# A change to a kernel

A Trainium2 kernel in raw Bass. Each change is traced through the code before it is run; then its result is given, and at the end why.

## The inputs

From the reference program:

~~~python
kernel_name = 'mk_xattn_ffn_d1_seqx_r4_6b7252'
~~~

The reference program's inputs, by name, type and shape:

~~~text
x: float32 [2, 512, 1024]
ctx_4096: float32 [2, 1024, 1024]
L0_xattn_x1_scale: float32 [1]
L0_xattn_x1_zp: float32 [1]
L0_xattn_x2_scale: float32 [1]
L0_xattn_x2_zp: float32 [1]
L0_ffn_gate_w: float32 [8, 1024]
L0_ffn_base_w: float32 [1024, 1024]
L0_ffn_base_b: float32 [1024]
L0_ffn_lora_A: float32 [8, 16, 1024]
L0_ffn_lora_B: float32 [8, 1024, 16]
~~~

## The kernel

This version passes the check below. Parts that the changes do not touch are left out, as marked.

~~~python
from contextlib import ExitStack
import concourse.bass as bass
from concourse import mybir
F32 = mybir.dt.float32
F32R = mybir.dt.float32r
F16 = mybir.dt.float16
I16 = mybir.dt.int16
U16 = mybir.dt.uint16
U32 = mybir.dt.uint32
ALU = mybir.AluOpType
ACT = mybir.ActivationFunctionType
P = 128
HALF = 512
CENTRE = 128.0
QMAX = 255.0
EPS = 1e-5
# ... lines 17 to 24 stand in the diff
    TILES = NB * S // P
    TPB = S // P
    KT = D // P
    CT = S2 // P
    AG = ag_t.shape[1] // KT
    ER = b_t.shape[0]
    E = AG - ER
    R = ER // E
    assert ER == P and D == 2 * HALF and CT == KT and TPB == RING and TILES == 2 * TPB
    x_d = x.rearrange("b (t p) d -> (b t) p d", p=P)
# ... lines 35 to 38 left out
    def sb(name, shape, dt, at=None):
        size = mybir.dt.size(dt)
        for n in shape[1:]:
            size *= n
        where = place[0] if at is None else at
        if at is None:
            place[0] += (size + 31) // 32 * 32
        return nc.alloc_sbuf_tensor_at(name, shape, dt, offset=where)
    with ExitStack() as stack:
        def psum(name, shape, dt=F32):
            return stack.enter_context(nc.psum_tensor(name, shape, dt))
        def sem(name):
            return stack.enter_context(nc.semaphore(name))
        x_sb = sb("x_sb", [P, TILES, D], F32)
        ring = sb("ring", [P, RING, D], F32)
        c2 = sb("c2", [P, CT, D], F16)
        w_hi = sb("w_hi", [P, KT, D], F32R)
        w_at = place[0]
        w_lo = sb("w_lo", [P, KT, D], F32R)
        w_raw = sb("w_raw", [P, KT, D], F32, at=w_at)
        ag = sb("ag", [P, KT, 2, AG], F32R)
        b_hi = sb("b_hi", [P, D], F32R)
        b_at = place[0]
        b_lo = sb("b_lo", [P, D], F32R)
        b_raw = sb("b_raw", [P, D], F32, at=b_at)
        y = sb("y", [P, D], F32)
        yt_at = place[0]
# ... lines 66 to 77 stand in the diff
        ones = sb("ones", [P, P], F16)
        iota = sb("iota", [P, E], F32)
        low_w = sb("low_w", [P, ER], F32)
        lt_hi = sb("lt_hi", [P, P], F32R)
        lt_lo = sb("lt_lo", [P, P], F32R)
        q_in = sb("q_in", [P, 4], F32)
# ... lines 84 to 98 stand in the diff
        low_g = sb("low_g", [P, AG], F32)
        top = sb("top", [P, 8], F32)
        top_i = sb("top_i", [P, 8], U32)
# ... lines 102 to 106 left out
        ps_even = [psum(f"ps_even{h}", [P, HALF]) for h in range(2)]
        ps_odd = [psum(f"ps_odd{h}", [P, HALF]) for h in range(2)]
        ps_att = [psum(f"ps_att{h}", [P, HALF]) for h in range(2)]
        ps_t = psum("ps_t", [P, HALF])
# ... lines 111 to 121 stand in the diff
        w_in = [sem(f"w_in{k}") for k in range(KT)]
# ... lines 123 to 139 stand in the diff
        rowsum_ready = sem("rowsum_ready")
        rowfix_ready = sem("rowfix_ready")
        cact_ready = sem("cact_ready")
        cpool_ready = sem("cpool_ready")
        c2_ready = sem("c2_ready")
# ... lines 145 to 156 stand in the diff
        ag_hi_ready = sem("ag_hi_ready")
# ... lines 158 to 164 stand in the diff
        top_ready = sem("top_ready")
        ex_ready = sem("ex_ready")
# ... lines 167 to 169 left out
        ltlo_ready = sem("ltlo_ready")
        ffn_half = sem("ffn_half")
        ffn_done = sem("ffn_done")
        out_ready = sem("out_ready")
        ss, ssd1, ssd2, ssdd = (q_ss[:, i:i + 1] for i in range(4))
# ... lines 175 to 177 left out
        def context_landed(eng, k):
            if k < TPB:
                eng.wait_ge(spare_in[k], 16)
            else:
                eng.wait_ge(ring_in[k % RING], 16 * (k // RING))
        def context_scaled(eng, k):
            if k in POOL_SCALED:
# ... lines 185 to 195 stand in the diff
        @block.sync
        def _(sp):
# ... lines 198 to 203 stand in the diff
                    sp.dma_start(context_raw(k), ctx_d[k]).then_inc(spare_in[k], 16)
                    return
# ... lines 206 to 221 stand in the diff
                load_context(k)
            for t in range(TILES):
                for h in range(2):
                    cols = slice(h * HALF, (h + 1) * HALF)
                    sp.wait_ge(out_ready, 2 * t + h + 1)
                    sp.dma_start(out_d[t][:, cols], x_sb[:, t, cols]).then_inc(stored, 16)
            sp.wait_ge(stored, 32 * TILES)
        @block.gpsimd
        def _(pool):
            steps = [0]
            def chain(ins):
# ... lines 233 to 243 stand in the diff
                pool.memset(iota[:, e:e + 1], float(e)).then_inc(consts, 1)
            def scale_context(k):
                pool.wait_ge(q_ready, 1)
                context_landed(pool, k)
                if k >= QSLOTS:
                    pool.wait_ge(c2_ready, k - QSLOTS + 1)
                pool.tensor_scalar(qc[:, k % QSLOTS, :], context_raw(k), q_rec[:, 2:3], q_in[:, 3:4],
# ... lines 251 to 307 stand in the diff
                if k >= QSLOTS:
# ... lines 309 to 314 stand in the diff
                    act.wait_ge(att_done, t - 3)
                act.activation(c1t[:, t % 4].rearrange("p k m -> p (k m)"), ps_th, ACT.Copy,
                               bias=-CENTRE).then_inc(c1t_ready, 1)
            def zero_point_row(t):
                act.wait_ge(c1_ready, t + 1)
                act.activation(junk[:, :], c1[:, t % 4, :], ACT.Copy, bias=-CENTRE,
                               accum_out=rowsum[:, t:t + 1]).then_inc(rowsum_ready, 1)
                if t == 0:
                    act.wait_ge(ss_ready, 1)
                act.wait_ge(rowsum_ready, t + 1)
                act.mul(rowfix[:, t:t + 1], rowsum[:, t:t + 1], ssd2).then_inc(rowfix_ready, 1)
            def zero_point_columns(b):
                act.wait_ge(colsum_psum, b + 1)
# ... lines 328 to 337 stand in the diff
                act.activation(w_hi[:, k, :], w_raw[:, k, :], ACT.Copy).then_inc(whi_ready, 1)
            def split_b_hi():
                act.wait_ge(b_in, 16)
                act.activation(b_hi[:, :], b_raw[:, :], ACT.Copy).then_inc(bhi_ready, 1)
            def split_ag_hi():
                act.wait_ge(ag_in, 16)
                act.activation(ag[:, :, 0, :], ag_raw[:, :].rearrange("p (k n) -> p k n", k=KT),
                               ACT.Copy).then_inc(ag_hi_ready, 1)
            def split_y_hi(t, g):
                act.wait_ge(yt_psum, 2 * t + g + 1)
                if t >= 2:
                    act.wait_ge(ffn_done, t - 1)
                act.activation(yt[:, t % 2, 0, 4 * g:4 * g + 4, :].rearrange("p k m -> p (k m)"), y_bank(t, g)[:, :],
                               ACT.Copy).then_inc(yhi_ready, 1)
            def exp_gate(t):
                act.wait_ge(top_ready, t + 1)
                act.activation(ex[:, :], top[:, 0:1], ACT.Exp, bias=top[:, 1:2], scale=-1.0).then_inc(ex_ready, 1)
            def split_low_hi(t):
                act.wait_ge(lowt_psum, t + 1)
                if t >= 1:
                    act.wait_ge(ffn_done, t)
# ... lines 359 to 427 stand in the diff
            def chain(ins):
# ... lines 429 to 438 stand in the diff
                dve.tensor_scalar(ssdd, ssd1, q_d[:, 3:4], float(S2), ALU.mult, ALU.mult).then_inc(ss_ready, 1)
# ... lines 440 to 473 stand in the diff
                    dve.wait_ge(att_done, TPB)
                dve.tensor_scalar(c2[:, k % CT, :], qc[:, k % QSLOTS, :], QMAX, -CENTRE,
                                  ALU.min, ALU.add).then_inc(c2_ready, 1)
            def add_attention(t):
# ... lines 478 to 493 stand in the diff
                    dve.wait_ge(yt_psum, 2 * t)
                dve.tensor_scalar(y[:, :], x_sb[:, t, :], mv[:, 1, t, 0:1], rstd[:, 1, t:t + 1],
                                  ALU.subtract, ALU.mult).then_inc(y_ready, 1)
            def split_y_lo(t, g):
                dve.wait_ge(yhi_ready, 2 * t + g + 1)
                ks = slice(4 * g, 4 * g + 4)
                dve.tensor_tensor(yt[:, t % 2, 1, ks, :].rearrange("p k m -> p (k m)"), y_bank(t, g)[:, :],
                                  yt[:, t % 2, 0, ks, :].rearrange("p k m -> p (k m)").bitcast(F32),
                                  ALU.subtract).then_inc(ylo_ready, 1)
            def split_w_lo(k):
# ... lines 504 to 509 stand in the diff
                                  ag[:, :, 0, :].bitcast(F32), ALU.subtract).then_inc(ag_ready, 1)
            def top_logits(t):
                dve.wait_ge(ag_done, t + 1)
                chain(dve.tensor_copy(low_g[:, :], ps_g[:, 0:AG]))
                chain(dve.tensor_tensor(low_g[:, :], low_g[:, :], ps_g[:, AG:2 * AG], ALU.add))
                dve.max(top[:, :], low_g[:, ER:AG]).then_inc(top_ready, 1)
            def weigh_low(t):
                dve.wait_ge(top_ready, t + 1)
# ... lines 518 to 520 left out
                dve.reciprocal(w0[:, :], den[:, :]).then_inc(dve_step, 1)
# ... lines 522 to 528 left out
                dve.scalar_tensor_tensor(out=low_w[:, :].rearrange("p (e r) -> p e r", e=E),
                                         in0=low_g[:, 0:ER].rearrange("p (e r) -> p e r", e=E), scalar=w0[:, :],
                                         in1=hot[:, 1, :].unsqueeze(2).broadcast_to([P, E, R]),
                                         op0=ALU.mult, op1=ALU.mult).then_inc(loww_ready, 1)
            def split_low_lo(t):
# ... lines 534 to 540 stand in the diff
                    cols = slice(h * HALF, (h + 1) * HALF)
# ... lines 542 to 620 stand in the diff
            t_bank_free = [None]
            def wait_t_bank():
                if t_bank_free[0] is not None:
                    pe.wait_ge(*t_bank_free[0])
            def transpose_c1(t):
                wait_t_bank()
                pe.wait_ge(c1_ready, t + 1)
                for k in range(KT):
                    ins = pe.transpose(ps_th[:, k * P:(k + 1) * P], c1[:, t % 4, k * P:(k + 1) * P], ident_h[:, :])
                ins.then_inc(c1t_psum, 1)
                t_bank_free[0] = (c1t_ready, t + 1)
            def transpose_y(t, g):
# ... lines 633 to 635 left out
                for k in range(4 * g, 4 * g + 4):
                    ins = pe.transpose(y_bank(t, g)[:, (k % 4) * P:(k % 4 + 1) * P], y[:, k * P:(k + 1) * P], ident_f[:, :])
                ins.then_inc(yt_psum, 1)
                if y_bank(t, g) is ps_t:
                    t_bank_free[0] = (ylo_ready, 2 * t + g + 1)
            def attention(t, k):
                pe.wait_ge(c2_ready, CT * (t // TPB) + k + 1)
# ... lines 643 to 654 stand in the diff
                                    start=(k == 0), stop=(k == CT - 1))
                if k == CT - 1:
                    ins.then_inc(att_done, 1)
            def column_sums_first(k):
                pe.wait_ge(c2_ready, k + 1)
                for h in range(2):
                    ins = pe.matmul(ps_even[h][:, :], ones[:, :], c2[:, k, h * HALF:(h + 1) * HALF],
                                    start=(k == 0), stop=(k == CT - 1))
                if k == CT - 1:
# ... lines 664 to 672 stand in the diff
                if t == 0:
# ... lines 674 to 680 stand in the diff
                    h, l = rows_of(0, t, k), rows_of(1, t, k)
                    if k == KT - 1:
                        pe.matmul(ps_g[:, 0:AG], l, ag[:, k, 0, :], start=False, stop=False)
                    ins = pe.matmul(ps_g[:, 0:2 * AG], h, ag[:, k, :, :].rearrange("p a n -> p (a n)"),
                                    start=(k == 0), stop=(k == KT - 1))
                    if k < KT - 1:
                        pe.matmul(ps_g[:, 0:AG], l, ag[:, k, 0, :], start=False, stop=False)
                ins.then_inc(ag_done, 1)
            def base(t, k, part, w, halves=(0, 1), start=False):
                for h in halves:
                    pe.matmul(ffn_bank[t % 2][h][:, :], rows_of(part, t, k), w[:, k, h * HALF:(h + 1) * HALF],
                              start=start, stop=False)
            def bank_free(t):
# ... lines 694 to 702 stand in the diff
            def lora(t, h):
                if h == 0:
                    pe.wait_ge(ltlo_ready, t + 1)
                    if t == 0:
                        pe.wait_ge(blo_ready, 1)
                cols = slice(h * HALF, (h + 1) * HALF)
                bank = ffn_bank[t % 2][h][:, :]
                pe.matmul(bank, lt_hi[:, :], b_hi[:, cols], start=False, stop=False)
# ... lines 711 to 717 stand in the diff
                attention(0, k)
            transpose_c1(1)
# ... lines 720 to 774 stand in the diff
            t = TILES - 1
            low_and_gate(t)
            bank_free(t)
            for k in range(KT):
                base(t, k, 0, w_hi, halves=(0,), start=(k == 0))
                base(t, k, 0, w_lo, halves=(0,))
# ... lines 781 to 816 left out
~~~

## The check

Each version is built for the chip and then run in the instruction-level simulator with its race detector on. The run must end, and the outputs must be finite and agree with the reference within bounds. A version can fail by a data race, a semaphore race, a deadlock, NaN or inf, wrong values, a read of memory that it has not written, or a refusal by the build. The simulator fills memory that was never written with NaN and refuses most reads of bytes that still belong to an earlier tile.

## Change 1, to the kernel above

~~~diff
--- before.py
+++ after.py
@@ -17,8 +17,9 @@
 SCALING = 2.0
 RING = 4
 QSLOTS = 3
-POOL_SCALED = (0, 3, 5, 7)
-POOL_WEIGHTS = (0, 1, 2)
+POOL_SCALED = (2, 5)
+ACT_X = (1, 2, 3)
+WARM_UP = 20
 def xattn_ffn(nc, x, ctx, scales, w_t, ag_t, b_t, base_b, out):
     NB, S, D = x.shape
     S2 = ctx.shape[1]
@@ -66,12 +67,11 @@
         yt = sb("yt", [P, 2, 2, KT, P], F32R)
         ag_raw = sb("ag_raw", [P, KT * AG], F32, at=yt_at + 2 * KT * P * 4)
         qc = sb("qc", [P, QSLOTS, D], U16)
-        qx = sb("qx", [P, D], I16)
+        qx = sb("qx", [P, 2, D], I16)
         c1 = sb("c1", [P, 4, D], F16)
         c1t = sb("c1t", [P, 4, KT, P], F16)
         junk = sb("junk", [P, D], F16)
         zfix = sb("zfix", [P, D], F32)
-        bias = sb("bias", [P, D], F32)
         csum = sb("csum", [P, D], F16)
         ident_f = sb("ident_f", [P, P], F32)
         ident_h = sb("ident_h", [P, P], F16)
@@ -84,15 +84,14 @@
         q_rec = sb("q_rec", [P, 4], F32)
         q_d = sb("q_d", [P, 4], F32)
         q_ss = sb("q_ss", [P, 4], F32)
-        eps = sb("eps", [P, 1], F32)
         stats = sb("stats", [P, 2, 2, 6], F32)
         mv = sb("mv", [P, 2, TILES, 2], F32)
-        ln_v = sb("ln_v", [P, 2, TILES], F32)
         r0 = sb("r0", [P, 2, TILES], F32)
         r_v = sb("r_v", [P, 2, TILES], F32)
         r_h = sb("r_h", [P, 2, TILES], F32)
         rstd = sb("rstd", [P, 2, TILES], F32)
         qa = sb("qa", [P, TILES], F32)
+        qn = sb("qn", [P, TILES], F32)
         qb = sb("qb", [P, TILES], F32)
         rowsum = sb("rowsum", [P, TILES], F32)
         rowfix = sb("rowfix", [P, TILES], F32)
@@ -111,11 +110,12 @@
         ps_g = psum("ps_g", [P, HALF])
         ffn_bank = [ps_odd, ps_even]
         def att_bank(t):
-            return ps_odd if t == 1 else ps_even if t == 3 else ps_att
+            return ps_odd if t == 1 else ps_even if t == 2 else ps_att
         def y_bank(t, g):
             return ps_g if (t, g) == (0, 1) else ps_t
         ps_th = ps_t[:, :].bitcast(F16)
         low_t = ps_g[:, HALF - P:HALF]
+        x0_rest = sem("x0_rest")
         x_in = [sem(f"x_in{t}") for t in range(TILES)]
         spare_in = [sem(f"spare_in{k}") for k in range(TPB)]
         ring_in = [sem(f"ring_in{r}") for r in range(RING)]
@@ -123,17 +123,14 @@
         ag_in = sem("ag_in")
         b_in = sem("b_in")
         q_loaded = sem("q_loaded")
-        bias_in = sem("bias_in")
         stored = sem("stored")
         consts = sem("consts")
         q_ready = sem("q_ready")
         ss_ready = sem("ss_ready")
         dve_step = sem("dve_step")
         pool_step = sem("pool_step")
-        var_ready = [sem(f"var_ready{i}") for i in range(2)]
-        logv_ready = [sem(f"logv_ready{i}") for i in range(2)]
-        r0_ready = [sem(f"r0_ready{i}") for i in range(2)]
-        qx_ready = sem("qx_ready")
+        qb_ready = sem("qb_ready")
+        qx_ready = [sem(f"qx_ready{t}") for t in range(TILES)]
         c1_ready = sem("c1_ready")
         c1t_psum = sem("c1t_psum")
         c1t_ready = sem("c1t_ready")
@@ -145,12 +142,12 @@
         csum_ready = sem("csum_ready")
         colsum_psum = sem("colsum_psum")
         zfix_ready = sem("zfix_ready")
-        zadd_ready = sem("zadd_ready")
+        zfix_added = {t: sem(f"zfix_added{t}") for t in range(2, TILES)}
         x1_first = sem("x1_first")
         att_done = sem("att_done")
         att_taken = sem("att_taken")
         y_ready = sem("y_ready")
-        xb_ready = sem("xb_ready")
+        bias_added = [sem(f"bias_added{t}") for t in range(TILES)]
         yt_psum = sem("yt_psum")
         yhi_ready = sem("yhi_ready")
         ylo_ready = sem("ylo_ready")
@@ -158,7 +155,6 @@
         ag_ready = sem("ag_ready")
         whi_ready = sem("whi_ready")
         wlo_ready = sem("wlo_ready")
-        wlop_ready = sem("wlop_ready")
         bhi_ready = sem("bhi_ready")
         blo_ready = sem("blo_ready")
         ag_done = sem("ag_done")
@@ -185,11 +181,6 @@
                 eng.wait_ge(cpool_ready, POOL_SCALED.index(k) + 1)
             else:
                 eng.wait_ge(cact_ready, act_scaled.index(k) + 1)
-        def weight_low(eng, k):
-            if k in POOL_WEIGHTS:
-                eng.wait_ge(wlop_ready, POOL_WEIGHTS.index(k) + 1)
-            else:
-                eng.wait_ge(wlo_ready, sum(j not in POOL_WEIGHTS for j in range(k + 1)))
         def rows_of(part, t, k):
             return yt[:, t % 2, part, k, :]
         block = stack.enter_context(nc.Block())
@@ -198,6 +189,14 @@
             def load_x(t):
                 if t >= TPB:
                     context_scaled(sp, t - TPB)
+                if t == 0:
+                    for h in range(2):
+                        cols = slice(h * HALF, (h + 1) * HALF)
+                        sp.dma_start(x_sb[:, 0, cols], x_d[0][:, cols]).then_inc(x_in[0] if h == 0 else x0_rest, 16)
+                    return
+                if t == TPB:
+                    for i in range(2, TPB):
+                        sp.wait_ge(zfix_added[i], 16)
                 sp.dma_start(x_sb[:, t, :], x_d[t]).then_inc(x_in[t], 16)
             def load_context(k):
                 if k < TPB:
@@ -206,16 +205,21 @@
                 if k >= 2 * RING:
                     context_scaled(sp, k - RING)
                 sp.dma_start(context_raw(k), ctx_d[k]).then_inc(ring_in[k % RING], 16)
-            for t in range(TPB):
-                load_x(t)
-                load_context(t)
-            for k in range(TPB, CT):
+            load_x(0)
+            load_context(0)
+            load_x(1)
+            load_context(1)
+            load_context(2)
+            load_x(2)
+            load_context(3)
+            load_context(4)
+            load_x(3)
+            for k in range(5, CT):
                 load_context(k)
             sp.dma_start(ag_raw[:, :], ag_t).then_inc(ag_in, 16)
             for k in range(KT):
                 sp.dma_start(w_raw[:, k, :], w_d[k]).then_inc(w_in[k], 16)
             sp.dma_start(b_raw[:, :], b_t).then_inc(b_in, 16)
-            sp.dma_start(bias[:, :], base_b.rearrange("(a d) -> a d", a=1).broadcast_to([P, D])).then_inc(bias_in, 16)
             for t in range(TPB, TILES):
                 load_x(t)
             for k in range(CT, 2 * CT):
@@ -233,11 +237,10 @@
                 steps[0] += 1
                 ins.then_inc(pool_step, 1)
                 pool.wait_ge(pool_step, steps[0])
-            pool.memset(eps[:, :], EPS).then_inc(consts, 1)
             chain(pool.memset(ident_f[:, :], 0.0))
             pool.affine_select(out=ident_f[:, :], in_=ident_f[:, :], compare_op=ALU.not_equal, fill=1.0, base=0,
                                pattern=[[-1, P]], channel_multiplier=1).then_inc(consts, 1)
-            pool.wait_ge(consts, 2)
+            pool.wait_ge(consts, 1)
             pool.tensor_copy(ident_h[:, :], ident_f[:, :]).then_inc(consts, 1)
             pool.memset(ones[:, :], 1.0).then_inc(consts, 1)
             for e in range(E):
@@ -251,57 +254,25 @@
                                    ALU.mult, ALU.add).then_inc(cpool_ready, 1)
             def add_zfix(t):
                 pool.wait_ge(zfix_ready, 2 * (t // TPB) + 2)
-                pool.wait_ge(qx_ready, t + 1)
-                pool.tensor_tensor(x_sb[:, t, :], x_sb[:, t, :], zfix[:, :], ALU.add).then_inc(zadd_ready, 1)
+                pool.wait_ge(qx_ready[t], 1)
+                pool.dma_start(x_sb[:, t, :], zfix[:, :], accum_op=ALU.add).then_inc(zfix_added[t], 16)
             def add_bias(t):
-                if t == 0:
-                    pool.wait_ge(bias_in, 16)
                 pool.wait_ge(y_ready, t + 1)
-                pool.tensor_tensor(x_sb[:, t, :], x_sb[:, t, :], bias[:, :], ALU.add).then_inc(xb_ready, 1)
-            def sum_context(k):
-                a = c2[:, 0, :] if k == 1 else csum[:, :]
-                if k > 1:
-                    pool.wait_ge(csum_ready, k - 1)
-                pool.wait_ge(c2_ready, CT + k + 1)
-                pool.tensor_tensor(csum[:, :], a, c2[:, k, :], ALU.add).then_inc(csum_ready, 1)
-            def split_w_lo(k):
-                pool.wait_ge(whi_ready, k + 1)
-                pool.tensor_tensor(w_lo[:, k, :], w_raw[:, k, :], w_hi[:, k, :].bitcast(F32),
-                                   ALU.subtract).then_inc(wlop_ready, 1)
-            def split_b_lo():
-                pool.wait_ge(bhi_ready, 1)
-                pool.tensor_tensor(b_lo[:, :], b_raw[:, :], b_hi[:, :].bitcast(F32),
-                                   ALU.subtract).then_inc(blo_ready, 1)
+                pool.dma_start(x_sb[:, t, :], base_b.rearrange("(a d) -> a d", a=1).broadcast_to([P, D]),
+                               accum_op=ALU.add).then_inc(bias_added[t], 16)
             for k in POOL_SCALED:
                 scale_context(k)
-            pool.wait_ge(x1_first, 1)
-            add_zfix(1)
-            pool.wait_ge(ag_ready, 1)
-            for k in POOL_WEIGHTS:
-                split_w_lo(k)
+            pool.tensor_scalar(iota[:, 0:1], iota[:, 1:2], EPS, -0.5, ALU.add, ALU.pow).then_inc(consts, 1)
             add_zfix(2)
             add_zfix(3)
-            split_b_lo()
-            add_bias(0)
-            add_bias(1)
-            for k in range(1, 6):
-                sum_context(k)
-            add_bias(2)
-            for k in range(6, CT):
-                sum_context(k)
+            for t in range(TPB - 1):
+                add_bias(t)
             for t in range(TPB, TILES):
                 add_zfix(t)
                 add_bias(t - 1)
             add_bias(TILES - 1)
         @block.scalar
         def _(act):
-            def first_guess(ln, t):
-                act.wait_ge(var_ready[ln], t + 1)
-                act.activation(ln_v[:, ln, t:t + 1], mv[:, ln, t, 1:2], ACT.Ln,
-                               bias=eps[:, :]).then_inc(logv_ready[ln], 1)
-                act.wait_ge(logv_ready[ln], t + 1)
-                act.activation(r0[:, ln, t:t + 1], ln_v[:, ln, t:t + 1], ACT.Exp,
-                               scale=-0.5).then_inc(r0_ready[ln], 1)
             def scale_context(k):
                 act.wait_ge(q_ready, 1)
                 context_landed(act, k)
@@ -309,6 +280,12 @@
                     act.wait_ge(c2_ready, k - QSLOTS + 1)
                 act.activation(qc[:, k % QSLOTS, :], context_raw(k), ACT.Relu, bias=q_in[:, 3:4],
                                scale=q_rec[:, 2:3]).then_inc(cact_ready, 1)
+            def scale_x(t):
+                act.wait_ge(qb_ready, t + 1)
+                if t >= 2:
+                    act.wait_ge(c1_ready, t - 1)
+                act.activation(qx[:, t % 2, :], x_sb[:, t, :], ACT.Relu, bias=qb[:, t:t + 1],
+                               scale=qa[:, t:t + 1]).then_inc(qx_ready[t], 1)
             def take_c1t(t):
                 act.wait_ge(c1t_psum, t + 1)
                 if t >= 4:
@@ -328,10 +305,11 @@
                 if b == 0:
                     act.wait_ge(ss_ready, 1)
                 else:
-                    act.wait_ge(zadd_ready, TPB - 1)
+                    act.wait_ge(x1_first, 2)
+                    for t in range(2, TPB):
+                        act.wait_ge(zfix_added[t], 16)
                 for h in range(2):
-                    bank = ps_even[h] if b == 0 else ps_att[h]
-                    act.activation(zfix[:, h * HALF:(h + 1) * HALF], bank[:, :], ACT.Identity, bias=ssdd,
+                    act.activation(zfix[:, h * HALF:(h + 1) * HALF], ps_even[h][:, :], ACT.Identity, bias=ssdd,
                                    scale=ssd1).then_inc(zfix_ready, 1)
             def split_w_hi(k):
                 act.wait_ge(w_in[k], 16)
@@ -359,69 +337,67 @@
                 act.activation(lt_hi[:, :], low_t, ACT.Copy).then_inc(lthi_ready, 1)
             act.dma_start(q_in[:, :], scales.rearrange("(a b) -> a b", a=1).broadcast_to([P, 4])).then_inc(q_loaded, 16)
             act.preload_act_table_set("natural_log_exp_and_others")
-            act.wait_ge(consts, 1)
-            first_guess(0, 0)
+            scale_context(0)
             scale_context(1)
             take_c1t(0)
-            first_guess(0, 1)
-            scale_context(2)
+            scale_x(1)
+            scale_context(3)
             take_c1t(1)
-            first_guess(0, 2)
             scale_context(4)
+            scale_x(2)
             scale_context(6)
             take_c1t(2)
-            first_guess(0, 3)
+            scale_context(7)
+            scale_x(3)
             zero_point_columns(0)
             take_c1t(3)
             split_ag_hi()
             split_w_hi(0)
-            first_guess(1, 0)
             split_w_hi(1)
             split_y_hi(0, 0)
             split_y_hi(0, 1)
-            for k in range(2, 5):
+            for k in range(2, KT):
                 split_w_hi(k)
-            first_guess(1, 1)
-            for k in range(5, KT):
-                split_w_hi(k)
+            exp_gate(0)
+            split_y_hi(1, 0)
+            split_y_hi(1, 1)
             split_b_hi()
-            for t in range(TILES):
-                if t + 1 > TPB - 1 and t + 1 < TILES:
-                    first_guess(1, t + 1)
+            zero_point_row(0)
+            split_low_hi(0)
+            exp_gate(1)
+            scale_context(CT)
+            scale_context(CT + 1)
+            zero_point_row(1)
+            split_y_hi(2, 0)
+            scale_context(CT + 2)
+            split_y_hi(2, 1)
+            split_low_hi(1)
+            scale_x(4)
+            zero_point_row(2)
+            scale_context(CT + 3)
+            zero_point_row(3)
+            scale_context(CT + 4)
+            scale_context(CT + 5)
+            for t in range(2, TILES):
+                if t == 2:
+                    scale_context(CT + 6)
                 exp_gate(t)
-                if t == 1 or t == 2:
-                    first_guess(1, t + 1)
-                if t == 0:
-                    zero_point_row(0)
-                    zero_point_row(1)
-                    scale_context(CT)
-                if t == 1:
-                    scale_context(CT + 3)
-                    scale_context(CT + 4)
+                if t <= TPB + 1:
+                    take_c1t(t + 2)
                 if t + 1 < TILES:
                     split_y_hi(t + 1, 0)
-                if 1 <= t <= TPB:
-                    first_guess(0, t + TPB - 1)
-                if t == 1:
-                    scale_context(CT + 5)
-                if t == 0:
-                    scale_context(CT + 1)
-                if t + 1 < TILES:
                     split_y_hi(t + 1, 1)
                 if t == 2:
+                    scale_context(CT + 7)
+                split_low_hi(t)
+                if t == 2:
                     zero_point_columns(1)
-                split_low_hi(t)
-                if 2 <= t <= TPB + 1:
-                    take_c1t(t + 2)
-                if 1 <= t <= TPB:
+                if t <= TPB:
+                    scale_x(t + TPB - 1)
+                if t == 2:
+                    zero_point_row(TPB)
+                if t <= TPB:
                     zero_point_row(t + TPB - 1)
-                if t == 0:
-                    zero_point_row(2)
-                    zero_point_row(3)
-                    scale_context(CT + 2)
-                if t == 1:
-                    scale_context(CT + 6)
-                    scale_context(CT + 7)
         @block.vector
         def _(dve):
             steps = [0]
@@ -429,10 +405,12 @@
                 steps[0] += 1
                 ins.then_inc(dve_step, 1)
                 dve.wait_ge(dve_step, steps[0])
+            def quant_reciprocals():
+                dve.wait_ge(q_loaded, 16)
+                chain(dve.reciprocal(q_rec[:, :], q_in[:, :]))
+                dve.tensor_scalar(q_d[:, :], q_in[:, :], -1.0, CENTRE, ALU.mult, ALU.add).then_inc(q_ready, 1)
             def quant_constants():
-                dve.wait_ge(q_loaded, 16)
-                dve.reciprocal(q_rec[:, :], q_in[:, :]).then_inc(q_ready, 1)
-                chain(dve.tensor_scalar(q_d[:, :], q_in[:, :], -1.0, CENTRE, ALU.mult, ALU.add))
+                dve.wait_ge(q_ready, 1)
                 chain(dve.tensor_scalar(ss, q_in[:, 0:1], q_in[:, 2:3], None, ALU.mult))
                 chain(dve.tensor_scalar(ssd1, ss, q_d[:, 1:2], None, ALU.mult))
                 chain(dve.tensor_scalar(ssd2, ss, q_d[:, 3:4], None, ALU.mult))
@@ -440,34 +418,44 @@
             def variance(ln, t):
                 if ln == 0:
                     dve.wait_ge(x_in[t], 16)
-                elif t == 0:
-                    dve.wait_ge(x1_first, 1)
+                elif t < 2:
+                    dve.wait_ge(x1_first, t + 1)
                 else:
                     dve.wait_ge(att_taken, 2 * t + 2)
                 dve.bn_stats(stats[:, ln, 0, :], x_sb[:, t, 0:HALF]).then_inc(dve_step, 1)
                 steps[0] += 1
+                if ln == 0 and t == 0:
+                    dve.wait_ge(x0_rest, 16)
                 chain(dve.bn_stats(stats[:, ln, 1, :], x_sb[:, t, HALF:D]))
-                dve.bn_aggr(mv[:, ln, t, :], stats[:, ln, :, :].rearrange("p a b -> p (a b)")).then_inc(var_ready[ln], 1)
+                chain(dve.bn_aggr(mv[:, ln, t, :], stats[:, ln, :, :].rearrange("p a b -> p (a b)")))
             def sharpen(ln, t):
                 g = r0[:, ln, t:t + 1]
-                dve.wait_ge(r0_ready[ln], t + 1)
                 chain(dve.tensor_scalar(r_v[:, ln, t:t + 1], mv[:, ln, t, 1:2], EPS, g, ALU.add, ALU.mult))
                 chain(dve.tensor_scalar(r_h[:, ln, t:t + 1], r_v[:, ln, t:t + 1], g, -0.5, ALU.mult, ALU.mult))
                 chain(dve.tensor_scalar(rstd[:, ln, t:t + 1], r_h[:, ln, t:t + 1], 1.5, g, ALU.add, ALU.mult))
-            def quantise_x(t):
+            def x_constants(t):
                 sharpen(0, t)
                 if t == 0:
                     dve.wait_ge(q_ready, 1)
-                chain(dve.tensor_scalar(qa[:, t:t + 1], rstd[:, 0, t:t + 1], q_rec[:, 0:1], None, ALU.mult))
-                chain(dve.tensor_scalar(qb[:, t:t + 1], mv[:, 0, t, 0:1], qa[:, t:t + 1], q_in[:, 1:2],
-                                        ALU.mult, ALU.subtract))
-                dve.tensor_scalar(qx[:, :], x_sb[:, t, :], qa[:, t:t + 1], qb[:, t:t + 1],
-                                  ALU.mult, ALU.subtract).then_inc(qx_ready, 1)
-                dve.wait_ge(qx_ready, t + 1)
+                chain(dve.tensor_scalar(qn[:, t:t + 1], rstd[:, 0, t:t + 1], q_rec[:, 0:1], -1.0, ALU.mult, ALU.mult))
+                dve.tensor_scalar(qa[:, t:t + 1], rstd[:, 0, t:t + 1], q_rec[:, 0:1], None,
+                                  ALU.mult).then_inc(dve_step, 1)
+                steps[0] += 1
+                dve.tensor_scalar(qb[:, t:t + 1], mv[:, 0, t, 0:1], qn[:, t:t + 1], q_in[:, 1:2],
+                                  ALU.mult, ALU.add).then_inc(qb_ready, 1)
+            def scale_x(t):
+                dve.wait_ge(qb_ready, t + 1)
+                dve.wait_ge(dve_step, steps[0])
+                if t >= 2:
+                    dve.wait_ge(c1_ready, t - 1)
+                dve.tensor_scalar(qx[:, t % 2, :], x_sb[:, t, :], qa[:, t:t + 1], qb[:, t:t + 1],
+                                  ALU.mult, ALU.add).then_inc(qx_ready[t], 1)
+            def cut_x(t):
+                dve.wait_ge(qx_ready[t], 1)
                 if t >= 4:
                     dve.wait_ge(c1t_psum, t - 3)
                     dve.wait_ge(rowsum_ready, t - 3)
-                dve.tensor_scalar(c1[:, t % 4, :], qx[:, :], 0.0, QMAX, ALU.max, ALU.min).then_inc(c1_ready, 1)
+                dve.tensor_scalar(c1[:, t % 4, :], qx[:, t % 2, :], 0.0, QMAX, ALU.max, ALU.min).then_inc(c1_ready, 1)
             def cut_context(k):
                 context_scaled(dve, k)
                 if k >= CT:
@@ -478,16 +466,22 @@
                 dve.wait_ge(att_done, t + 1)
                 if t == 0:
                     dve.wait_ge(ss_ready, 1)
-                else:
-                    dve.wait_ge(zadd_ready, t)
+                elif t > 1:
+                    dve.wait_ge(zfix_added[t], 16)
                 for h in range(2):
                     cols = slice(h * HALF, (h + 1) * HALF)
                     dve.scalar_tensor_tensor(out=x_sb[:, t, cols], in0=att_bank(t)[h][:, :], scalar=ss,
                                              in1=x_sb[:, t, cols], op0=ALU.mult, op1=ALU.add).then_inc(att_taken, 1)
-            def add_zfix_first():
+            def add_zfix(t):
                 dve.wait_ge(zfix_ready, 2)
-                dve.wait_ge(att_taken, 2)
-                dve.tensor_tensor(x_sb[:, 0, :], x_sb[:, 0, :], zfix[:, :], ALU.add).then_inc(x1_first, 1)
+                dve.wait_ge(att_taken, 2 * t + 2)
+                dve.tensor_tensor(x_sb[:, t, :], x_sb[:, t, :], zfix[:, :], ALU.add).then_inc(x1_first, 1)
+            def sum_context(k):
+                a = c2[:, 0, :] if k == 1 else csum[:, :]
+                if k > 1:
+                    dve.wait_ge(csum_ready, k - 1)
+                dve.wait_ge(c2_ready, CT + k + 1)
+                dve.tensor_tensor(csum[:, :], a, c2[:, k, :], ALU.add).then_inc(csum_ready, 1)
             def normalise_x1(t):
                 sharpen(1, t)
                 if t >= 1:
@@ -504,6 +498,10 @@
                 dve.wait_ge(whi_ready, k + 1)
                 dve.tensor_tensor(w_lo[:, k, :], w_raw[:, k, :], w_hi[:, k, :].bitcast(F32),
                                   ALU.subtract).then_inc(wlo_ready, 1)
+            def split_b_lo():
+                dve.wait_ge(bhi_ready, 1)
+                dve.tensor_tensor(b_lo[:, :], b_raw[:, :], b_hi[:, :].bitcast(F32),
+                                  ALU.subtract).then_inc(blo_ready, 1)
             def split_ag_lo():
                 dve.wait_ge(ag_hi_ready, 1)
                 dve.tensor_tensor(ag[:, :, 1, :], ag_raw[:, :].rearrange("p (k n) -> p k n", k=KT),
@@ -534,7 +532,7 @@
                 dve.wait_ge(lthi_ready, t + 1)
                 dve.tensor_tensor(lt_lo[:, :], low_t, lt_hi[:, :].bitcast(F32), ALU.subtract).then_inc(ltlo_ready, 1)
             def finish_tile(t):
-                dve.wait_ge(xb_ready, t + 1)
+                dve.wait_ge(bias_added[t], 16)
                 dve.wait_ge(rowfix_ready, t + 1)
                 for h in range(2):
                     dve.wait_ge(ffn_done if h else ffn_half, t + 1)
@@ -542,79 +540,111 @@
                     dve.scalar_tensor_tensor(out=x_sb[:, t, cols], in0=ffn_bank[t % 2][h][:, :],
                                              scalar=rowfix[:, t:t + 1], in1=x_sb[:, t, cols],
                                              op0=ALU.add, op1=ALU.add).then_inc(out_ready, 1)
-            quant_constants()
             variance(0, 0)
-            quantise_x(0)
+            quant_reciprocals()
+            x_constants(0)
+            scale_x(0)
+            cut_x(0)
             cut_context(0)
             variance(0, 1)
+            x_constants(1)
             cut_context(1)
-            quantise_x(1)
             variance(0, 2)
             cut_context(2)
-            quantise_x(2)
+            cut_x(1)
+            x_constants(2)
             cut_context(3)
             variance(0, 3)
             cut_context(4)
-            quantise_x(3)
+            cut_x(2)
+            x_constants(3)
             cut_context(5)
             cut_context(6)
+            cut_x(3)
             cut_context(7)
+            quant_constants()
             add_attention(0)
-            add_zfix_first()
+            add_zfix(0)
             variance(1, 0)
             normalise_x1(0)
             split_ag_lo()
+            add_attention(1)
+            add_zfix(1)
             split_y_lo(0, 0)
             split_y_lo(0, 1)
-            add_attention(1)
             variance(1, 1)
+            normalise_x1(1)
+            add_attention(2)
+            top_logits(0)
+            split_w_lo(0)
+            weigh_low(0)
+            split_w_lo(1)
+            split_y_lo(1, 0)
+            split_w_lo(2)
+            split_y_lo(1, 1)
+            variance(1, 2)
+            normalise_x1(2)
             split_w_lo(3)
-            normalise_x1(1)
+            top_logits(1)
             split_w_lo(4)
+            split_low_lo(0)
             split_w_lo(5)
-            for t in range(TILES):
-                if TPB - 1 <= t < TILES - 1:
+            weigh_low(1)
+            split_w_lo(6)
+            split_w_lo(7)
+            split_b_lo()
+            cut_context(CT)
+            cut_context(CT + 1)
+            sum_context(1)
+            finish_tile(0)
+            split_y_lo(2, 0)
+            variance(0, 4)
+            split_y_lo(2, 1)
+            split_low_lo(1)
+            x_constants(4)
+            add_attention(3)
+            variance(1, 3)
+            cut_x(4)
+            normalise_x1(3)
+            cut_context(CT + 2)
+            sum_context(2)
+            top_logits(2)
+            cut_context(CT + 3)
+            sum_context(3)
+            weigh_low(2)
+            cut_context(CT + 4)
+            sum_context(4)
+            finish_tile(1)
+            split_y_lo(3, 0)
+            cut_context(CT + 5)
+            sum_context(5)
+            split_y_lo(3, 1)
+            cut_context(CT + 6)
+            sum_context(6)
+            split_low_lo(2)
+            cut_context(CT + 7)
+            sum_context(7)
+            variance(0, 5)
+            x_constants(5)
+            cut_x(5)
+            for t in range(3, TILES):
+                if t + 1 < TILES:
                     add_attention(t + 1)
                     variance(1, t + 1)
                 top_logits(t)
-                if t == 0:
-                    split_w_lo(6)
-                    split_w_lo(7)
-                if 1 <= t < TPB - 1:
-                    variance(1, t + 1)
-                    if t == 1:
-                        cut_context(CT)
-                if TPB - 1 <= t < TILES - 1:
+                if t + 1 < TILES:
                     normalise_x1(t + 1)
                 weigh_low(t)
-                if 1 <= t < TPB - 1:
-                    normalise_x1(t + 1)
-                if t == 1:
-                    cut_context(CT + 1)
-                    cut_context(CT + 2)
                 if t + 1 < TILES:
                     split_y_lo(t + 1, 0)
-                if t == 0:
-                    add_attention(2)
-                if t >= 1:
-                    finish_tile(t - 1)
-                if t == 1:
-                    cut_context(CT + 3)
-                    cut_context(CT + 4)
-                if 1 <= t <= TPB:
-                    variance(0, t + TPB - 1)
+                finish_tile(t - 1)
                 if t + 1 < TILES:
                     split_y_lo(t + 1, 1)
-                if t == 1:
-                    cut_context(CT + 5)
                 split_low_lo(t)
-                if t == 0:
-                    add_attention(3)
-                if 1 <= t <= TPB:
-                    quantise_x(t + TPB - 1)
-                if t == 1:
-                    cut_context(CT + 6)
-                    cut_context(CT + 7)
+                if t <= TPB:
+                    variance(0, t + TPB - 1)
+                    x_constants(t + TPB - 1)
+                    cut_x(t + TPB - 1)
             finish_tile(TILES - 1)
         @block.tensor
         def _(pe):
@@ -643,12 +673,10 @@
                 if k == 0:
                     pe.wait_ge(c1t_ready, t + 1)
                     if t == 2:
+                        pe.wait_ge(zfix_ready, 2)
+                    if t == 3:
                         pe.wait_ge(att_taken, 2)
-                    if t == 3:
-                        pe.wait_ge(zfix_ready, 2)
-                    if t == TPB:
-                        pe.wait_ge(zfix_ready, 4)
-                    if t > TPB:
+                    if t >= TPB:
                         pe.wait_ge(att_taken, 2 * t)
                 for h in range(2):
                     ins = pe.matmul(att_bank(t)[h][:, :], c1t[:, t % 4, k, :], c2[:, k, h * HALF:(h + 1) * HALF],
@@ -664,9 +692,9 @@
                     ins.then_inc(colsum_psum, 1)
             def column_sums_second():
                 pe.wait_ge(csum_ready, CT - 1)
-                pe.wait_ge(att_taken, 2 * 2 + 2)
+                pe.wait_ge(out_ready, 4)
                 for h in range(2):
-                    ins = pe.matmul(ps_att[h][:, :], ones[:, :], csum[:, h * HALF:(h + 1) * HALF],
+                    ins = pe.matmul(ps_even[h][:, :], ones[:, :], csum[:, h * HALF:(h + 1) * HALF],
                                     start=True, stop=True)
                 ins.then_inc(colsum_psum, 1)
             def low_and_gate(t):
@@ -674,7 +702,7 @@
                     pe.wait_ge(ag_ready, 1)
                     pe.wait_ge(ylo_ready, 2)
                 else:
-                    pe.wait_ge(ltlo_ready, t)
+                    pe.wait_ge(top_ready, t)
                 for k in range(KT):
                     if t >= 1 and k % 4 == 0:
                         pe.wait_ge(ylo_ready, 2 * t + k // 4 + 1)
@@ -694,9 +722,11 @@
                 if t == 0:
                     pe.wait_ge(att_taken, 4)
                 elif t == 1:
-                    pe.wait_ge(att_taken, 8)
+                    pe.wait_ge(att_taken, 6)
                 else:
                     pe.wait_ge(out_ready, 2 * (t - 1))
+                    if t == 3:
+                        pe.wait_ge(zfix_ready, 4)
             def transpose_low(t):
                 pe.wait_ge(loww_ready, t + 1)
                 pe.transpose(low_t, low_w[:, :], ident_f[:, :]).then_inc(lowt_psum, 1)
@@ -711,7 +741,10 @@
                 pe.matmul(bank, lt_hi[:, :], b_lo[:, cols], start=False, stop=False)
                 ins = pe.matmul(bank, lt_lo[:, :], b_hi[:, cols], start=False, stop=True)
                 ins.then_inc(ffn_done if h else ffn_half, 1)
-            pe.wait_ge(consts, 4)
+            pe.wait_ge(consts, 3)
+            for _i in range(WARM_UP):
+                pe.matmul(ps_g[:, :], ones[:, :], ones[:, :].unsqueeze(1).broadcast_to([P, HALF // P, P]),
+                          start=True, stop=True)
             transpose_c1(0)
             for k in range(3):
                 column_sums_first(k)
@@ -720,55 +753,71 @@
             for k in range(3, 5):
                 column_sums_first(k)
                 attention(0, k)
-            for k in range(5):
-                attention(1, k)
+                attention(1, k - 3)
             transpose_c1(2)
             for k in range(5, CT):
+                column_sums_first(k)
                 attention(0, k)
-                column_sums_first(k)
+                attention(1, k - 3)
+            transpose_c1(3)
+            for k in range(CT - 3, CT):
                 attention(1, k)
-            transpose_c1(3)
-            for t in (2, 3):
-                for k in range(CT):
-                    attention(t, k)
-            transpose_y(0, 0)
-            transpose_y(0, 1)
+            for k in range(CT):
+                attention(2, k)
+            for k in range(CT):
+                attention(3, k)
+                if k == 3:
+                    transpose_y(0, 0)
+                    transpose_y(0, 1)
             low_and_gate(0)
             bank_free(0)
             for k in range(KT):
                 pe.wait_ge(whi_ready, k + 1)
                 base(0, k, 0, w_hi, start=(k == 0))
                 base(0, k, 1, w_hi)
-                if k == 5:
+                if k == 3:
                     transpose_y(1, 0)
+                if k == 6:
+                    transpose_y(1, 1)
+            low_and_gate(1)
+            bank_free(1)
             for k in range(KT):
-                weight_low(pe, k)
+                base(1, k, 0, w_hi, start=(k == 0))
+                base(1, k, 1, w_hi)
+                if k == 3:
+                    transpose_low(0)
+            for k in range(KT):
+                pe.wait_ge(wlo_ready, k + 1)
                 base(0, k, 0, w_lo)
-                if k == 1:
-                    transpose_y(1, 1)
-                if k == 5:
-                    transpose_low(0)
             lora(0, 0)
             lora(0, 1)
-            for t in range(1, TILES - 1):
+            transpose_low(1)
+            transpose_y(2, 0)
+            for k in range(KT):
+                base(1, k, 0, w_lo)
+                if k == 3:
+                    transpose_y(2, 1)
+            lora(1, 0)
+            lora(1, 1)
+            for t in range(2, TILES - 1):
                 low_and_gate(t)
                 bank_free(t)
                 for k in range(KT):
                     base(t, k, 0, w_hi, start=(k == 0))
                     base(t, k, 0, w_lo)
                     base(t, k, 1, w_hi)
+                    if k == 1 and 2 <= t <= TPB + 1:
+                        transpose_c1(t + 2)
                     if k == 3:
                         transpose_y(t + 1, 0)
                     if k == 5:
                         transpose_y(t + 1, 1)
-                    if k == 5 and t == 2:
-                        column_sums_second()
                     if k == 6:
                         transpose_low(t)
-                    if k == 6 and 2 <= t <= TPB + 1:
-                        transpose_c1(t + 2)
                 lora(t, 0)
                 lora(t, 1)
+                if t == 2:
+                    column_sums_second()
                 if 2 <= t <= TPB + 1:
                     for k in range(CT):
                         attention(t + 2, k)
~~~

### Trace

1. The hunks in order.
- Constants: `POOL_SCALED = (2, 5)`, `ACT_X`, `WARM_UP = 20`; `POOL_WEIGHTS` goes.
- SBUF: `qx` gets two slots, `qn` is added; `bias`, `eps` and `ln_v` go. `r0` stays allocated.
- PSUM: `att_bank(2)` becomes `ps_even`, `att_bank(3)` `ps_att`.
- Semaphores: `x0_rest`, `qb_ready`, `qx_ready[t]`, `zfix_added[t]` and `bias_added[t]` are added; `bias_in`, `var_ready`, `logv_ready`, `r0_ready`, `zadd_ready`, `xb_ready` and `wlop_ready` go.
- SP: x tile 0 loads in halves; the load order changes; `load_x(4)` waits for `zfix_added[2..3]`.
- Pool: two accumulating DMAs replace adds; its sums and splits go; one `pow` instruction writes `iota[:, 0:1]`.
- ACT: `first_guess` is removed; `scale_x` is added; the order changes.
- DVE: `x_constants`, `scale_x` and `cut_x` are new; `sharpen` loses a wait; `sum_context` and `split_b_lo` arrive.
- PE: warm-up matmuls, new order, column sums of batch 1 in `ps_even`.

2. Space. `qx` grows from 2048 to 4096 bytes, `bias` frees 4096, and `qn` takes 32 bytes where `ln_v` frees 64. The total falls. Closed.

3. SP loads. `variance(0, 0)` waits `x_in[0]` at 16 for the first half and `x0_rest` at 16 before reading `x_sb[:, t, HALF:D]`. Later readers of x tile 0 on DVE follow that wait. The two halves use separate semaphores, as the Trainium skill's page on DMA bandwidth and descriptors advises for DMAs in flight. Closed.

4. Constants count. Before: eps 1, affine 2, `ident_h` 3, `ones` 4, iota 4+E. After: affine 1, `ident_h` 2, `ones` 3, iota 3+E, `pow` 4+E. PE waits `consts` at 3, which covers `ident_h` and `ones` for the warm-up. The warm-up operand `ones[:, :].unsqueeze(1).broadcast_to([P, 4, P])` has 512 columns, one bank of `ps_g`, and each matmul has `start=True`. Closed for PE.

5. The `pow` instruction: `pool.tensor_scalar(iota[:, 0:1], iota[:, 1:2], EPS, -0.5, ALU.add, ALU.pow)`. It reads 1.0 and writes (1.00001)^-0.5, about 0.999995, over the 0.0 that `pool.memset(iota[:, e:e + 1], float(e))` stored for e = 0. Does it race with the memsets? `scale_context(5)` waits `c2_ready` at 3, and `cut_context(2)` waited for `cpool_ready` 1, raised by a Pool instruction issued after the memsets. No race stands out. The value of column 0 is nevertheless no longer 0. The comparison that reads `iota` is in left-out lines of `weigh_low`, so the effect on the weights is a doubt only.

6. LayerNorm's first guess. Old writer: `act.activation(r0[:, ln, t:t + 1], ln_v[...], ACT.Exp, scale=-0.5).then_inc(r0_ready[ln], 1)`. Old reader: `sharpen`, after `dve.wait_ge(r0_ready[ln], t + 1)`. The diff removes `first_guess` and all its calls. The new `sharpen` still begins `g = r0[:, ln, t:t + 1]` and then runs `chain(dve.tensor_scalar(r_v..., mv[:, ln, t, 1:2], EPS, g, ALU.add, ALU.mult))`. Does any new line write `r0`?
- `variance` ends in `bn_aggr` into `mv` and writes no `r0`.
- `x_constants` writes `qn`, `qa`, `qb`; `sharpen` writes `r_v`, `r_h`, `rstd`.
- Pool writes `ident_f`, `ident_h`, `ones`, `iota`, `qc` and, by DMA, `x_sb`. Its only `pow` goes to `iota`.
- ACT writes no `r0`.
- The left-out spots are declarations, the helper `context_raw`, parts of `weigh_low`, some lines of `transpose_y`, the end of the PE block and the host code behind it. The hunk around `variance` and `sharpen` has 44 new lines, and 44 are printed, so nothing is hidden there.
- Could another tensor alias `r0`? It comes from `sb` without `at`, so its bytes are its own; the printed overlays are `w_raw`, `b_raw` and `ag_raw`.
The suspicion stands: DVE reads `r0[:, 0, 0]` at `x_constants(0)`, near the start, with nobody having written it.

7. What follows: the run can fail at the read itself, as a read of memory that it has not written; were it let through, it would give NaN from the fill, and `r_v`, `r_h` and `rstd` would take it, then `qa` and `qb`. `c1` passes through `ALU.max` with 0.0, so it might clean it, but `normalise_x1` uses `rstd[:, 1, t]` unclamped. The run cannot give correct numbers whatever the schedule.

8. `qx` slots. ACT's `scale_x(2)` writes slot 0 after `c1_ready` ≥ 1, that is after `cut_x(0)`; `scale_x(3)` after 2; `scale_x(4)` after 3. ACT waits `qb_ready` only, while `qa` is raised on `dve_step` just before `qb` on the same strict FIFO engine. Closed.

9. Accumulating DMAs. `add_zfix(2)` waits `zfix_ready` 2 and `qx_ready[2]`, so `x_sb[:, 2]` has been read; `add_attention(2)` waits `zfix_added[2]` at 16. `add_bias(t)` waits `y_ready`, the last read before `finish_tile`, which waits `bias_added[t]`. Accumulation issued from GpSimd is the form the Trainium skill's DMA page requires. `zfix` is overwritten only after `x1_first` 2 and `zfix_added[2..3]`. Closed.

10. PSUM. `attention(2)` on `ps_even` waits `zfix_ready` 2, so the column sums are read; `attention(3)` on `ps_att` waits `att_taken` 2. `bank_free(1)` waits 6, covering tiles 0 to 2. `column_sums_second` waits `out_ready` 4, so tile 1 has left `ps_even`, and `bank_free(3)` waits `zfix_ready` 4. Closed.

11. Deadlock around batch 1. DVE's `cut_x(5)` needs ACT's `scale_x(5)`, behind `zero_point_columns(1)`, which needs `colsum_psum` 2. PE gives that after `lora(2, 1)`, which needs `ltlo_ready` 3 from `split_low_lo(2)`, already before `cut_x(5)` on DVE, and `out_ready` 4 from `finish_tile(1)`, also earlier. `sum_context(7)` is earlier too. No cycle.

12. Weighing. Certain on every schedule and earliest is the read of `r0`, whose writer was removed along with its wait. The changed `iota[:, 0:1]` comes later and rests partly on unseen lines. The forecast is a failure by a read of never-written memory; the same read would show as NaN if the simulator reported only the value.

Verdict before the run: it reads memory that it has not written, or goes out of bounds (chance of passing: 3 in 100).

### Result

The version was refused by the build.

~~~text
AssertionError: tensor_scalar on nc.gpsimd: op0=add and op1=pow must each be one of bypass, add, subtract, mult, max, min, is_equal, is_gt, is_ge, is_le, is_lt, the Pool engine's TENSOR_SCALAR op set (neuron-cc: NCC_IXCG966 "Instruction engine check failed (Pool)"; a bit-vector op pair is a Vector-engine-only form there, NCC_IBIR766). not_equal and the bit-vector ops run on nc.vector.tensor_scalar; divide, pow, mod and abs_max on neither engine's tensor_scalar
  line 862, in kernel: xattn_ffn(nc, aps["in_x"], aps["in_ctx"], aps["in_scales"], aps["in_w_t"], aps["in_ag_t"],
  line 233, in xattn_ffn: @block.gpsimd
  line 265, in _: pool.tensor_scalar(iota[:, 0:1], iota[:, 1:2], EPS, -0.5, ALU.add, ALU.pow).then_inc(consts, 1)
~~~

## Trying a fix

The build refuses line 265: `pool.tensor_scalar(iota[:, 0:1], ...)` carries `ALU.pow`, which the message allows on neither engine's `tensor_scalar`. The change added that line. It would also put about 0.999995 over the 0.0 in `iota`'s first column, so it must go. Its `consts` increment had kept the total at 4+E after `eps` left; a left-out line likely waits for that. Splitting the `ones` memset supplies the increment before the `iota` writes, with PE waiting for 4. Behind the refusal lies step 6's fault: `sharpen` reads `r0` without a writer. A guess is needed without `pow` and without returning `first_guess` to ACT. DVE can supply it in `sharpen`: ten averaging steps towards the square root of variance plus `EPS`, then its reciprocal.

~~~diff
--- before.py
+++ after.py
@@ -243,5 +243,6 @@
             pool.wait_ge(consts, 1)
             pool.tensor_copy(ident_h[:, :], ident_f[:, :]).then_inc(consts, 1)
-            pool.memset(ones[:, :], 1.0).then_inc(consts, 1)
+            for h in range(2):
+                pool.memset(ones[:, h * (P // 2):(h + 1) * (P // 2)], 1.0).then_inc(consts, 1)
             for e in range(E):
                 pool.memset(iota[:, e:e + 1], float(e)).then_inc(consts, 1)
@@ -263,5 +264,4 @@
             for k in POOL_SCALED:
                 scale_context(k)
-            pool.tensor_scalar(iota[:, 0:1], iota[:, 1:2], EPS, -0.5, ALU.add, ALU.pow).then_inc(consts, 1)
             add_zfix(2)
             add_zfix(3)
@@ -431,4 +431,14 @@
             def sharpen(ln, t):
                 g = r0[:, ln, t:t + 1]
+                v = r_v[:, ln, t:t + 1]
+                root = r_h[:, ln, t:t + 1]
+                twice = rstd[:, ln, t:t + 1]
+                chain(dve.tensor_scalar(v, mv[:, ln, t, 1:2], EPS, None, ALU.add))
+                chain(dve.tensor_scalar(root, v, 0.5, 0.5, ALU.mult, ALU.add))
+                for _i in range(10):
+                    chain(dve.reciprocal(g, root))
+                    chain(dve.tensor_scalar(twice, g, v, root, ALU.mult, ALU.add))
+                    chain(dve.tensor_scalar(root, twice, 0.5, None, ALU.mult))
+                chain(dve.reciprocal(g, root))
                 chain(dve.tensor_scalar(r_v[:, ln, t:t + 1], mv[:, ln, t, 1:2], EPS, g, ALU.add, ALU.mult))
                 chain(dve.tensor_scalar(r_h[:, ln, t:t + 1], r_v[:, ln, t:t + 1], g, -0.5, ALU.mult, ALU.mult))
@@ -742,5 +752,5 @@
                 ins = pe.matmul(bank, lt_lo[:, :], b_hi[:, cols], start=False, stop=True)
                 ins.then_inc(ffn_done if h else ffn_half, 1)
-            pe.wait_ge(consts, 3)
+            pe.wait_ge(consts, 4)
             for _i in range(WARM_UP):
                 pe.matmul(ps_g[:, :], ones[:, :], ones[:, :].unsqueeze(1).broadcast_to([P, HALF // P, P]),
~~~

No `pow` remains, `iota` keeps its first 0.0, and `consts` again ends at 4+E. Each new DVE instruction is chained, so `r0` is written and waited for before `sharpen` reads it. Ten averaging steps and the existing sharpening suffice for variances from about 1e-5 to 1e5. The risks are many more `dve_step` counts, values that differ in the last bits before quantisation, and a race in the new order that the refusal hid. Chance of passing: 70 in 100.

The patched version failed with a data race.

~~~text
PsumBankConflict: PSUM bank conflict (core 0): DVE READ(ps_g) and the earlier PE WRITE(ps_g) both use PSUM bank 7, partitions 0-31, and nothing orders them: the earlier instruction is PE instruction #229 and engine DVE is only synchronized with PE instructions through #212. Two engines may not access one 2048-byte PSUM bank within the same 32-partition quadrant at the same time, reads included and whether or not their bytes overlap (here partitions 0-127 on PE and 0-127 on DVE): the bank is one single-ported RAM per partition and the hardware does not arbitrate. On trn2 the NEFF runs to completion and NRT reports TRAINIUM_NC_ERROR_TYPE_PSUM_COLLISION (NRT_EXEC_COMPLETED_WITH_ERR, code 1004), a colliding read can return corrupted data and a colliding Activation or DVE write is mostly dropped; measured for every pairing of a PE write, an Activation read or write and a DVE read or write in one block, clean across quadrants and across banks. Order the two with a semaphore wait, or put them on different banks. (neuron-cc's scheduler fences such pairs, in a pass concourse does not run; Til
~~~

### A second try, on top of the first

The first patch cured the refusal and the read of `r0`; this race, which the change brought and the refusal hid, is separate. Counting PE's transposes and matmuls from the first warm-up, #212 is the last matmul of `low_and_gate(1)`, which raises `ag_done` to 2, and #229 is `transpose_low(0)`, after sixteen `base(1, ...)` matmuls. `top_logits(1)` waits for `ag_done` 2 only and then reads `ps_g`, while `transpose_low(0)` waits for `loww_ready` 1 only and writes `low_t` in the same bank. The change moved that transpose behind `low_and_gate(1)`. This repair holds PE until `top_logits(1)` has read the bank, which `top_ready` 2 marks. From tile 1 on, `transpose_low(t)` comes before any `low_and_gate(t + 1)` on PE, and `loww_ready` t + 1 comes after `top_logits(t)`, so only t == 0 needs the extra wait.

~~~diff
--- before.py
+++ after.py
@@ -740,4 +740,6 @@
             def transpose_low(t):
                 pe.wait_ge(loww_ready, t + 1)
+                if t == 0:
+                    pe.wait_ge(top_ready, 2)
                 pe.transpose(low_t, low_w[:, :], ident_f[:, :]).then_inc(lowt_psum, 1)
             def lora(t, h):
~~~

`top_ready` 2 is raised after both chained reads of `ps_g`, so the transpose follows them. No cycle arises: `top_logits(1)` needs `low_and_gate(1)`, the transposes of tile 1 and `split_w_lo(3)`, and none of them waits for `transpose_low(0)`. The later `ps_g` writes stand behind `ltlo_ready` in `lora`. What remains is a further race or deadlock later in the new order, or values outside the bounds, since the run stopped before the end. Chance of passing: 72 in 100.

The patched version passed the check.

The run confirms both patches together up to the check's bounds; the patched version was not run on a chip. They cure the refusal, the unwritten `r0` and the race. Splitting `ones` rested on a guess at left-out lines, and no run tested it alone. PE now holds `transpose_low(0)`, and the work queued behind it, until `top_logits(1)` has read `ps_g`. DVE takes 33 more chained instructions per `sharpen`; ACT stays free of `first_guess`.

## Why change 1 failed

The message gives the deciding rule: both operations of a Pool `tensor_scalar` must be in the engine's set. Before the change the printed one, in `scale_context`, used `ALU.mult, ALU.add`, both in it.

For the race on `ps_g`, the Trainium skill's PSUM page has two engines collide in one bank and quadrant even on disjoint columns. Before, `transpose_low(0)` preceded `low_and_gate(1)` on PE, and that function waited `ltlo_ready`.

On a chip. The build refuses this version, so no program exists and nothing reaches a chip.

The trace in hindsight. Step 5 quoted the faulty line, worked out its value and looked for a race, but assumed that Pool accepts `ALU.pow`. A new ALU op on an engine called for a legality check before its value mattered. Step 12 then ranked a run-time read first, though a build refusal precedes any run.

Steps 6 and 7 found a real second fault in the code: `r0` has no writer. The refusal kept it from being run. The patched version writes `r0` on DVE in `sharpen`.

Step 10 closed PSUM without visiting `ps_g`. The move of `transpose_low(0)` on PE and the change of `low_and_gate` from `ltlo_ready` to `top_ready` called for a list of that bank's readers and writers. The first try's run showed this third fault.

To carry over. When a change adds a Pool `tensor_scalar` or alters the ops of one, check both ALU ops against the engine's allowed set before tracing values or order, since a refusal by the build comes ahead of every run-time fault.
